# A change to a kernel

A Trainium2 kernel in raw Bass. Each change is traced through the code before it is run; then its result is given, and at the end why.

## The inputs

From the reference program:

~~~python
kernel_name = 'mk_recurrent_d1_jaxref_r2_e43003'
_drawn_inputs = setup_inputs
def setup_inputs(seed: int=0):
    np.random.seed(seed)
    _w = jnp.asarray
    def _L0_attn_setup():
        import jax, jax.numpy as jnp
        import numpy as np
        B, C, L = (64, 256, 2048)
        key = jax.random.key(seed)
        x = jax.random.normal(key, (B, C, L), dtype=jnp.float32)
        return {'x': x}
    _L0_attn_in = _L0_attn_setup()
    def _L0_ffn_setup():
        import jax, jax.numpy as jnp
        import numpy as np
        def sparsemax(z):
            E = z.shape[-1]
            z_sorted = -jnp.sort(-z, axis=-1)
            z_cum = jnp.cumsum(z_sorted, axis=-1)
            k = jnp.arange(1, E + 1, dtype=z.dtype)
            support = 1.0 + k * z_sorted > z_cum
            k_z = jnp.sum(support, axis=-1, keepdims=True)
            tau_sum = jnp.take_along_axis(z_cum, k_z.astype(jnp.int32) - 1, axis=-1)
            tau = (tau_sum - 1.0) / k_z.astype(z.dtype)
            return jnp.maximum(z - tau, 0.0)
        key = jax.random.key(seed)
        ks = jax.random.split(key, 6)
        B, S, D_IN, D_OUT, E, R = (8, 1024, 2048, 2048, 8, 16)
        x = jax.random.normal(ks[0], (B, S, D_IN), dtype=jnp.float32)
        W_base = jax.random.normal(ks[1], (D_OUT, D_IN), dtype=jnp.float32) * D_IN ** (-0.5)
        b_base = jax.random.normal(ks[2], (D_OUT,), dtype=jnp.float32) * 0.01
        W_router = jax.random.normal(ks[3], (E, D_IN), dtype=jnp.float32) * D_IN ** (-0.5)
        b_router = jnp.zeros((E,), dtype=jnp.float32)
        lora_A = jax.random.normal(ks[4], (E, D_IN, R), dtype=jnp.float32) * D_IN ** (-0.5)
        lora_B = jnp.zeros((E, R, D_OUT), dtype=jnp.float32)
        return {'x': x, 'W_base': W_base, 'b_base': b_base, 'W_router': W_router, 'b_router': b_router, 'lora_A': lora_A, 'lora_B': lora_B}
    _L0_ffn_in = _L0_ffn_setup()
    _d = {'L0_attn_x': _L0_attn_in['x'], 'L0_ffn_W_base': _L0_ffn_in['W_base'], 'L0_ffn_b_base': _L0_ffn_in['b_base'], 'L0_ffn_W_router': _L0_ffn_in['W_router'], 'L0_ffn_b_router': _L0_ffn_in['b_router'], 'L0_ffn_lora_A': _L0_ffn_in['lora_A'], 'L0_ffn_lora_B': _L0_ffn_in['lora_B']}
    _x0 = _d['L0_attn_x']
    _d['L0_attn_x'] = jax.random.normal(jax.random.fold_in(jax.random.key(seed), 1), (2, 2048, 2048), dtype=_x0.dtype)
    del _x0
    return _d
def setup_inputs(seed=0):
    import zlib
    import numpy as np
    out = dict(_drawn_inputs(seed))
    spreads = {'L0_ffn_b_router': (0.0, 0.658), 'L0_ffn_lora_B': (0.0, 0.1)}
    factors = {'L0_ffn_b_base': 8.0}
    for name, (base, spread) in spreads.items():
        noise = np.random.default_rng([zlib.crc32(name.encode()), seed]).standard_normal(out[name].shape)
        drawn = base * np.exp(spread * noise) if base else spread * noise
        out[name] = jnp.asarray(drawn.astype(out[name].dtype))
    for name, factor in factors.items():
        out[name] = (out[name] * factor).astype(out[name].dtype)
    return out
~~~

## The kernel

This version passes the check below. Parts that the changes do not touch are left out, as marked.

~~~python
def build(nc, x, W, b_base, Wr, b_router, lora_A, lora_B, out, g_dram):
    from contextlib import ExitStack
    import concourse.bass as bass
    from concourse import mybir
    F32, F16, BF16, U32 = mybir.dt.float32, mybir.dt.float16, mybir.dt.bfloat16, mybir.dt.uint32
    ALU = mybir.AluOpType
    ACT = mybir.ActivationFunctionType
    AX = mybir.AxisListType
    ds = bass.ds
    P = 128
    _, C, L = x.shape
    O = W.shape[0]
    E, _, R = lora_A.shape
    ER = E * R
    KB = L // P
    CH = 512
    NQ = L // CH
    BPQ = CH // P
    HALF = KB // 2
    PAIRS = C // P
    AUG = ER + E
    XS = 2.0 ** 8
    EPS = 1e-5
    AHEAD = 1
    EXP = 1 << 23
    B_PAIRS = 8
    B_STATS = PAIRS // B_PAIRS
    D_STEPS = B_PAIRS
    D_PAIRS = (PAIRS - B_PAIRS) // D_STEPS
    B_TILES = 2 * B_PAIRS
    WT = O // P
    IT_A, IT_R, IT_AT, IT_W = 0, 1, 2, 3
    ITEMS = IT_W + WT
    G_X0 = 0
    G_A = G_X0 + 4
    G_X1 = G_A + 4
    G_AT = G_X1 + 4
    G_W = G_AT + 4
    G_X2 = G_W + 4 * WT
    TB = G_X2 - 4 * 2
    HB = TB - 4
    PX = 8
    xr = x.rearrange("b c l -> (b c) l")
    outr = out.rearrange("b c l -> (b c) l")
    with ExitStack() as ctx:
        def sb(name, shape, dt):
            return ctx.enter_context(nc.sbuf_tensor(name, shape, dt))
        def sem(name):
            return ctx.enter_context(nc.semaphore(name))
# ... lines 50 to 67 left out
        pair_tab = sb("pair_tab", [P, 2, 2, 2], F32)
        bn = sb("bn", [P, 2, NQ, 6], F32)
        mv = sb("mv", [P, 2, 2], F32)
        vare = sb("vare", [P, 2], F32)
# ... lines 72 to 102 left out
        xo = [work[:, (2 + k) * CH:(3 + k) * CH] for k in range(2)]
        na = [work[:, (4 + k) * CH:(5 + k) * CH] for k in range(2)]
        gx = [work[:, (6 + k) * CH:(7 + k) * CH] for k in range(2)]
        ones = sb("ones", [P, P], F32)
        zb = [ctx.enter_context(nc.psum_tensor(f"zb{k}", [P, CH], F32)) for k in range(4)]
        tp = [ctx.enter_context(nc.psum_tensor(f"tp{k}", [P, CH], F32)) for k in range(2)]
        hb = ctx.enter_context(nc.psum_tensor("hb", [P, CH], F32))
        hwb = ctx.enter_context(nc.psum_tensor("hwb", [P, CH], F32))
        dsum = hwb[:, P:P + 2 * KB]
        s_const = sem("s_const")
        s_bias = sem("s_bias")
        s_ident = sem("s_ident")
        s_x0 = sem("s_x0")
        s_item = [sem(f"s_item{k}") for k in range(4)]
        s_ag = sem("s_ag")
        s_l1 = sem("s_l1")
        s_scaled = sem("s_scaled")
        s_at = sem("s_at")
        s_diag = sem("s_diag")
        s_zused = sem("s_zused")
        s_rt = sem("s_rt")
        s_rhi = sem("s_rhi")
        s_row = sem("s_row")
        s_rowu = sem("s_rowu")
        s_var = sem("s_var")
        s_std = sem("s_std")
        s_rstd = sem("s_rstd")
        s_xc = [sem(f"s_xc{k}") for k in range(2)]
        s_xn = sem("s_xn")
        s_tp = sem("s_tp")
        s_hi = sem("s_hi")
        s_lo = sem("s_lo")
        s_h = sem("s_h")
        s_hw = sem("s_hw")
        s_hwtp = sem("s_hwtp")
        s_hwT = sem("s_hwT")
        s_z = sem("s_z")
        s_zb = sem("s_zb")
        s_g = sem("s_g")
        s_gst = [sem(f"s_gst{k}") for k in range(2)]
        s_xp = sem("s_xp")
        s_xnp = sem("s_xnp")
        s_acc0 = sem("s_acc0")
        s_acc = sem("s_acc")
        s_dsum = sem("s_dsum")
        s_d = sem("s_d")
        s_e = sem("s_e")
        s_fin = sem("s_fin")
        s_fl = [sem(f"s_fl{k}") for k in range(2)]
        s_nrm = sem("s_nrm")
        s_out = [sem(f"s_out{k}") for k in range(2)]
        TILES_D = 2 * D_PAIRS
        early = [("early", n, q) for n in range(2) for q in range(NQ)]
        units, per_tile = [], {}
        for t in range(TILES_D):
            share = [early.pop(0) for _ in range(2 * NQ // TILES_D)]
            per_tile[t] = []
            for group in (share[0:2], share[2:3], [("tile", t, 0)], [("tile", t, 1)], share[3:] + [("tile", t, 2)],
                          [("tile", t, 3)]):
                per_tile[t].append(range(len(units), len(units) + len(group)))
                units += group
        assert not early and len(units) == TILES_D * NQ + 2 * NQ
        UNITS = len(units)
        load_count, total = [], [0, 0]
        for k, u in enumerate(units):
            total[k % 2] += 48 if u[0] == "early" else 32
            load_count.append(total[k % 2])
        fin0 = 2
        def tile_of(i, t):
            return B_TILES + TILES_D * i + t, B_PAIRS + D_PAIRS * i + t // 2, t % 2
        def next_of(j, n):
            return (j, 1) if n == 0 else (j + 1, 0)
        def rows(n, j):
            return ds(j * P + n * C, P)
        def cols(q):
            return slice(q * CH, (q + 1) * CH)
        def unit_place(i, u):
            kind, t, q = u
            if kind == "early":
                return t, i, q, None
            T, j, n = tile_of(i, t)
            return n, j, q, T
        block = ctx.enter_context(nc.Block())
        @block.sync
        def _(sp):
            for n in range(2):
                sp.dma_start(raw0[n], xr[rows(n, 0), :]).then_inc(s_x0, 16)
            sp.dma_start(stage[IT_A].rearrange("p (e v) -> p e v", e=E),
                         lora_A.rearrange("e (p k) r -> p e (k r)", p=P)).then_inc(s_item[IT_A], 16)
            sp.dma_start(stage[IT_R][0:E, :], Wr).then_inc(s_item[IT_R], 16)
            def load_chunk(T, j, n, q, group=None):
                if group is not None:
                    sp.wait_ge(s_tp, group + 1)
                sp.dma_start(xc[:, q % 2, :], xr[rows(n, j), cols(q)]).then_inc(s_xc[q % 2], 16)
            def load_w(m):
                k = (IT_W + m) % 4
                sp.dma_start(stage[k], W[m * P:(m + 1) * P, :]).then_inc(s_item[k], 16)
            load_w(0)
            sp.wait_ge(s_ag, 1)
            load_w(1)
            sp.wait_ge(s_rt, 1)
            load_w(2)
            sp.dma_start(b_lora[:, :], lora_B.rearrange("e r o -> (e r) o")).then_inc(s_const, 16)
            sp.dma_start(bias_r[:, :], b_router.rearrange("(a e) -> a e", a=1).to_broadcast([P, E]))\
                .then_inc(s_const, 16)
            for m in range(3, WT):
                sp.wait_ge(s_tp, G_AT + 4 * (m - 2))
                load_w(m)
                if m == 4:
                    sp.dma_start(bias[:, :], b_base.rearrange("(a o) -> a o", a=1).to_broadcast([P, O]))\
                        .then_inc(s_bias, 16)
                    for q in range(2):
                        load_chunk(2, 1, 0, q)
            def load_pair(p, order):
                sp.wait_ge(s_acc, AHEAD + order)
                for n in range(2):
                    sp.dma_start(xp[n], xr[rows(n, p), :]).then_inc(s_xp, 16)
            for n in range(2):
                sp.wait_ge(s_tp, G_X2 - 4 * (2 - n))
                sp.dma_start(xp[n], xr[rows(n, 1), :]).then_inc(s_xp, 16)
            load_chunk(2, 1, 0, 2, G_X2)
            load_chunk(2, 1, 0, 3, G_X2 + 1)
            def load_next(T, i, n, qs):
                nj, nn = next_of(i, n)
                for q in qs:
                    load_chunk(T + 1, nj, nn, q, TB + 4 * (T + 1) + q - 2)
            def early_pair(i, first=False):
                for n in range(2):
                    T = 2 * i + n
                    if first and n == 0:
                        load_next(T, i, n, (0, 1))
                        load_pair(0, 1)
                        load_next(T, i, n, (2, 3))
                        load_pair(2, 2)
                    else:
                        load_pair(B_STATS * i + n, B_STATS * i + n)
                        load_next(T, i, n, range(NQ))
            early_pair(1, first=True)
            with sp.Fori(2, B_PAIRS) as i:
                early_pair(i)
            for k in range(2):
                sp.wait_ge(s_gst[k], AHEAD + 16 * B_TILES * 2)
            def load_unit(i, k, ahead=0):
                n, j, q, _ = unit_place(i, units[k])
                b = k % 2
                down = ahead * P
                sp.dma_start(xa[b], xr[down:, :][rows(n, j), cols(q)]).then_inc(s_fl[b], 16)
                sp.dma_start(xo[b], xr[down:, :][rows(1 - n, j), cols(q)]).then_inc(s_fl[b], 16)
                if units[k][0] == "early":
                    sp.dma_start(gx[b], g_dram[down:, :][ds(j * P + n * B_PAIRS * P, P), cols(q)])\
                        .then_inc(s_fl[b], 16)
            def store_unit(i, k, last):
                n, j, q, _ = unit_place(i, units[k])
                sp.wait_ge(s_fin, fin0 + UNITS * i + k + 1)
                sp.dma_start(outr[rows(n, j), cols(q)], na[k % 2]).then_inc(s_out[k % 2], 16)
                if k + 2 < UNITS:
                    load_unit(i, k + 2)
                elif not last:
                    load_unit(i, k + 2 - UNITS, 1)
            sp.wait_ge(s_fin, fin0)
            load_unit(0, 0)
            load_unit(0, 1)
            def final_step(i, last=False):
                for t in range(TILES_D):
                    T, j, n = tile_of(i, t)
                    nj, nn = next_of(j, n)
                    e0, e1, f0, f1, f2, f3 = per_tile[t]
                    def load_next(q):
                        if last and t == TILES_D - 1:
                            return
                        sp.wait_ge(s_tp, TB + PX + 4 * (T + 1) + q - 1)
                        sp.dma_start(xc[:, q % 2, :], xr[rows(nn, nj), cols(q)]).then_inc(s_xc[q % 2], 16)
                    load_next(2)
                    for k in e0:
                        store_unit(i, k, last)
                    load_next(3)
                    for k in e1:
                        store_unit(i, k, last)
                    for group in (f0, f1, f2, f3):
                        for k in group:
                            store_unit(i, k, last)
            with sp.Fori(0, D_STEPS - 1) as i:
                final_step(i)
            final_step(D_STEPS - 1, last=True)
            for k in range(2):
                sp.wait_ge(s_out[k], AHEAD + 16 * D_STEPS * UNITS // 2)
        @block.gpsimd
        def _(pool):
            nc.gpsimd.memset(ident[:, :], 0.0).then_inc(s_ident, 1)
            nc.gpsimd.memset(ones[:, :], 1.0).then_inc(s_ident, 1)
            nc.gpsimd.memset(one8[:, :], 1.0).then_inc(s_ident, 1)
            for e in range(E):
                nc.gpsimd.memset(kio[:, e:e + 1], float(e + 1)).then_inc(s_ident, 1)
            for s in (s_hw, s_hwT, s_hwtp, s_z, s_acc, *s_gst, *s_out):
                nc.gpsimd.nop().then_inc(s, AHEAD)
            for tab in (mean, rs):
# ... lines 299 to 302 left out
            for n in range(2):
                pool.wait_ge(s_tp, G_X2 - 4 * n)
                nc.gpsimd.memset(acc[n], 0.0).then_inc(s_acc0, 1)
        IDENT = 6 + E
        def item_dst(w, a, m, q):
            if m >= IT_W:
                return w[:, 4 * q:4 * q + 4, (m - IT_W) * P:(m - IT_W + 1) * P]
            return a[:, 4 * q:4 * q + 4, 0:ER]
        def item_group(m):
            return G_AT if m == IT_AT else G_W + 4 * (m - IT_W)
        def x_group(T):
            return (G_X0, G_X1, G_X2)[T]
        @block.scalar
        def _(act):
            def row_sums(m, halves=(0, 1)):
                np_ = E if m == IT_R else P
                if 0 in halves:
                    if m == IT_AT:
                        act.wait_ge(s_at, 1)
                    else:
                        act.wait_ge(s_item[m % 4], 16 * (m // 4 + (m % 4 != IT_AT)))
                for h in halves:
                    part = slice(h * HALF, (h + 1) * HALF)
                    if m == IT_AT:
                        spare = a_lo[:, part, 0:ER]
                    else:
                        at = (m - IT_W if m >= IT_W else WT - 1) * P
                        spare = w_lo[0:np_, part, at:at + P]
                    nc.scalar.activation(spare, stage[m % 4][0:np_, :].rearrange("p (k c) -> p k c", k=KB)[:, part, :],
                                         ACT.Abs, accum_out=l1[0:np_, h, m:m + 1]).then_inc(s_l1, 1)
            def root():
                nc.scalar.activation(std[:, :], vare[:, :], ACT.Sqrt).then_inc(s_std, 1)
            def evacuate(dst, bank, group):
                act.wait_ge(s_tp, group + 1)
                nc.scalar.activation(dst, tp[bank][:, :].rearrange("p (k r) -> p k r", k=4), ACT.Copy)\
                    .then_inc(s_hi, 1)
            def item_hi(m):
                for q in range(4):
                    evacuate(item_dst(w_hi, a_hi, m, q), q % 2, item_group(m) + q)
                    if q % 2 == 1 and m + 2 < ITEMS:
                        row_sums(m + 2, (q // 2,))
            def hi_part(n, q, group):
                evacuate(xt_hi[:, n, 4 * q:4 * q + 4, :], q % 2, group)
            def hwT_out(T, n):
                act.wait_ge(s_hwtp, AHEAD + T + 1)
                nc.scalar.activation(hwT[:, n, :], hwb[0:ER, 0:P], ACT.Copy).then_inc(s_hwT, 1)
            def silu(count, b):
                act.wait_ge(s_zb, count + 1)
                nc.scalar.activation(zs[:, b, :], zs[:, b, :], ACT.Silu).then_inc(s_g, 1)
            def store_g(count, b, n, j, q):
                act.wait_ge(s_g, count + 1)
                act.dma_start(g_dram[ds(j * P + n * B_PAIRS * P, P), cols(q)], zs[:, b, :]).then_inc(s_gst[b], 16)
            act.wait_ge(s_var, 1)
            root()
            row_sums(IT_R)
            act.wait_ge(s_rt, 1)
            nc.scalar.activation(a_hi[:, :, ER:AUG], hb[:, 0:P].rearrange("p (k e) -> p k e", e=E), ACT.Copy)\
                .then_inc(s_rhi, 1)
            for q in range(4):
                hi_part(0, q, G_X0 + q)
            row_sums(IT_W)
            for q in range(4):
                hi_part(1, q, G_X1 + q)
            row_sums(IT_AT)
            item_hi(IT_AT)
            for m in range(IT_W, ITEMS):
                item_hi(m)
                c, place = divmod(m - IT_W - 4, 4)
                if c == 0 and place < 2:
                    hwT_out(place, place)
                if c >= 1 and place < 2:
                    silu(2 * (c - 1) + place, place)
                    store_g(2 * (c - 1) + place, place, place, 0, c - 1)
            def pair_root(p):
                act.wait_ge(s_var, p + 1)
                root()
            def pair_norm(order, scale=r2, offset=std):
                for n in range(2):
                    nc.scalar.activation(xp[n], xp[n], ACT.Identity, scale=scale[:, n:n + 1],
                                         bias=offset[:, n:n + 1]).then_inc(s_xnp, 1)
            pair_root(1)
            for n in range(2):
                silu(4 + n, n)
                store_g(4 + n, n, n, 0, 2)
            act.wait_ge(s_rstd, 2)
            pair_norm(0)
            act.wait_ge(s_z, AHEAD + 7)
            for q in range(4):
                hi_part(0, q, G_X2 + q)
            for n in range(2):
                silu(6 + n, n)
                store_g(6 + n, n, n, 0, 3)
            def early_tile(i, n, first=False, last=False):
                T = 2 * i + n
                p = B_STATS * i + n
                def hi(q):
                    hi_part(1 - n, q, TB + 4 * (T + 1) + q)
                def norm_stats():
                    pair_root(p)
                    act.wait_ge(s_rstd, p + 1)
                    pair_norm(p)
                if first:
                    act.wait_ge(s_z, AHEAD + 4 * T)
                    hi(0)
                    act.wait_ge(s_xp, 64)
                    pair_norm(1, rstd[:, :, 0], nmr[:, :, 0])
                else:
                    norm_stats()
                    act.wait_ge(s_z, AHEAD + 4 * T)
                    hi(0)
                hi(1)
                hwT_out(T, n)
                if last:
                    act.wait_ge(s_d, 1)
                    nc.scalar.activation(ex[:, :], ex[:, :], ACT.Exp).then_inc(s_e, 1)
                hi(2)
                if last:
                    load_ahead(i + 1, n, 0)
                silu(4 * T, 0)
                silu(4 * T + 1, 1)
                store_g(4 * T, 0, n, i, 0)
                store_g(4 * T + 1, 1, n, i, 1)
                hi(3)
                if last:
                    load_ahead(i + 1, n, 1)
                silu(4 * T + 2, 0)
                store_g(4 * T + 2, 0, n, i, 2)
                if first:
                    norm_stats()
                silu(4 * T + 3, 1)
                store_g(4 * T + 3, 1, n, i, 3)
            def load_ahead(j, n, q):
                act.dma_start(xc[:, q, :], xr[rows(n, j), cols(q)]).then_inc(s_xc[q], 16)
            early_tile(1, 0, first=True)
            early_tile(1, 1)
            with act.Fori(2, B_PAIRS - 1) as i:
                for n in range(2):
                    early_tile(i, n)
            early_tile(B_PAIRS - 1, 0)
            early_tile(B_PAIRS - 1, 1, last=True)
            def norm_unit(i, k):
                n, j, q, _ = unit_place(i, units[k])
                b = k % 2
                act.wait_ge(s_fl[b], total[b] * i + load_count[k])
                act.wait_ge(s_out[b], AHEAD + 16 * (UNITS // 2 * i + k // 2))
                f = pair_tab[:, 0 if units[k][0] == "early" else 1]
                nc.scalar.activation(na[b], xa[b], ACT.Identity, scale=f[:, 0, n:n + 1], bias=f[:, 1, n:n + 1])
                nc.scalar.activation(xo[b], xo[b], ACT.Identity, scale=f[:, 0, 1 - n:2 - n],
                                     bias=f[:, 1, 1 - n:2 - n]).then_inc(s_nrm, 1)
            def pair_columns(slot, j):
                act.drain()
                nc.scalar.copy(pair_tab[:, slot, 0, :], rstd[:, :, ds(j, 1)].rearrange("p n a -> p (n a)"))
                nc.scalar.copy(pair_tab[:, slot, 1, :], nmr[:, :, ds(j, 1)].rearrange("p n a -> p (n a)"))
                act.drain()
            def final_step(i, last=False):
                pair_columns(0, i)
                for t in range(TILES_D):
                    T, j, n = tile_of(i, t)
                    if n == 0:
                        pair_columns(1, j)
                    e0, e1, f0, f1, f2, f3 = per_tile[t]
                    def norms(group):
                        for k in group:
                            norm_unit(i, k)
                    def hi(q):
                        if last and t == TILES_D - 1:
                            return
                        hi_part(1 - n, q, TB + PX + 4 * (T + 1) + q)
                        if q >= 2 and not (last and t >= TILES_D - 2):
                            load_ahead(j + 1, n, q - 2)
                    norms(e0)
                    act.wait_ge(s_z, AHEAD + 4 * T)
                    hi(0)
                    norms(e1)
                    hi(1)
                    hwT_out(T, n)
                    norms(f0)
                    silu(4 * T, 0)
                    silu(4 * T + 1, 1)
                    hi(2)
                    norms(f1)
                    hi(3)
                    silu(4 * T + 2, 0)
                    norms(f2)
                    silu(4 * T + 3, 1)
                    norms(f3)
            with act.Fori(0, D_STEPS - 1) as i:
                final_step(i)
            final_step(D_STEPS - 1, last=True)
        @block.vector
        def _(dve):
            v = nc.vector
            def row_stats(src):
                for n in range(2):
                    for q in range(NQ):
                        v.bn_stats(bn[:, n, q, :], src[n][:, cols(q)])
                dve.drain()
                for n in range(2):
                    v.bn_aggr(mv[:, n, :], bn[:, n, :, :])
                dve.drain()
                v.tensor_scalar(vare[:, :], mv[:, :, 1], EPS, None, ALU.add).then_inc(s_var, 1)
            def row_tables(j, count):
                dve.wait_ge(s_std, count)
                v.reciprocal(r2[:, :], std[:, :])
                dve.drain()
                v.scalar_tensor_tensor(out=std[:, :], in0=mv[:, :, 0], scalar=-1.0, in1=r2[:, :],
                                       op0=ALU.mult, op1=ALU.mult)
                v.tensor_copy(mean[:, :, ds(j, 1)].rearrange("p n a -> p (n a)"), mv[:, :, 0])
                v.tensor_scalar(rs[:, :, ds(j, 1)].rearrange("p n a -> p (n a)"), r2[:, :], XS, None, ALU.mult)
                v.tensor_copy(rstd[:, :, ds(j, 1)].rearrange("p n a -> p (n a)"), r2[:, :])
                dve.drain()
                v.tensor_copy(nmr[:, :, ds(j, 1)].rearrange("p n a -> p (n a)"), std[:, :]).then_inc(s_rstd, 1)
            def scale_of(m):
                np_ = E if m == IT_R else P
                one = slice(m, m + 1)
                dve.wait_ge(s_l1, 2 * {IT_R: 1, IT_W: 2, IT_AT: 3}.get(m, m))
                v.tensor_scalar(l1[0:np_, 0, one], l1[0:np_, 0, one], l1[0:np_, 1, one], 2.0 ** -100, ALU.add, ALU.max)
                dve.drain()
                v.tensor_scalar(eb[0:np_, one], l1[0:np_, 0, one].bitcast(U32), 0xFF * EXP, None, ALU.bitwise_and)
                dve.drain()
                v.tensor_scalar(sc[0:np_, one], eb[0:np_, one], -1.0, float((2 * 127 + 14) * EXP), ALU.mult, ALU.add)
                v.tensor_scalar(us[0:np_, one], eb[0:np_, one], float(-(14 + 8) * EXP), None, ALU.add)
                dve.drain()
                v.tensor_scalar(isc[0:np_, one], sc[0:np_, one].bitcast(F32), XS, None, ALU.mult)
            def scale_half(m, h):
                np_ = E if m == IT_R else P
                half = stage[m % 4][0:np_, h * L // 2:(h + 1) * L // 2]
                v.tensor_scalar(half, half, sc[0:np_, m:m + 1].bitcast(F32), None, ALU.mult).then_inc(s_scaled, 1)
            def scale_item(m):
                scale_of(m)
                scale_half(m, 0)
                scale_half(m, 1)
            def norm_raw(n, q):
                v.tensor_scalar(xc[:, q % 2, :], raw0[n][:, cols(q)], mean[:, n, 0:1], rs[:, n, 0:1],
                                ALU.subtract, ALU.mult).then_inc(s_xn, 1)
            def norm_chunk(T, j, n, q):
                dve.wait_ge(s_xc[q % 2], 16 * (2 * (T - 2) + q // 2 + 1))
                v.tensor_scalar(xc[:, q % 2, :], xc[:, q % 2, :], mean[:, n, ds(j, 1)], rs[:, n, ds(j, 1)],
                                ALU.subtract, ALU.mult).then_inc(s_xn, 1)
            def split(dst, hi, bank, count):
                dve.wait_ge(s_hi, count)
                v.tensor_tensor(dst, tp[bank][:, :].rearrange("p (k r) -> p k r", k=4), hi, ALU.subtract)\
                    .then_inc(s_lo, 1)
            def lo_part(n, q, count):
                split(xt_lo[:, n, 4 * q:4 * q + 4, :], xt_hi[:, n, 4 * q:4 * q + 4, :], q % 2, count)
            def item_lo(m, between):
                for q in range(4):
                    split(item_dst(w_lo, a_lo, m, q), item_dst(w_hi, a_hi, m, q), q % 2, item_group(m) + q + 1 - 4)
                    if q < 3 and m + 1 < ITEMS:
                        scale_of(m + 1) if q == 0 else scale_half(m + 1, q - 1)
                    for slot, work_, *args in between:
                        if slot == q:
                            work_(*args)
            def build_diag(slot, columns):
                for a, (col, np_) in enumerate(columns):
                    v.tensor_scalar(slot[0:np_, a * P:a * P + np_], ident[0:np_, 0:np_], col, None, ALU.mult)
                dve.drain()
                v.memset(sp_n[:, :], 0.0).then_inc(s_diag, 1)
            def build_rows(c):
                if c:
                    dve.wait_ge(s_row, 2 * c + 1)
                for k, table in enumerate((us[:, :].bitcast(F32), isc[:, :])):
                    build_diag(diag[k], [(table[:, IT_W + 4 * c + a:IT_W + 4 * c + a + 1], P) for a in range(4)])
            def read_rows(c):
                dve.wait_ge(s_row, 2 * c + 2)
                v.tensor_copy(unscale[:, cols(c)], hwb[:, :]).then_inc(s_rowu, 1)
                dve.wait_ge(s_row, 2 * c + 3)
                v.tensor_tensor(b_lora[:, cols(c)], b_lora[:, cols(c)], hb[:, :], ALU.mult).then_inc(s_rowu, 1)
# ... lines 571 to 608 left out
            def mix_h(T):
                dve.wait_ge(s_h, T + 1)
                dve.wait_ge(s_hwtp, AHEAD + T)
                v.tensor_tensor(haug[:, :], hb[:, 0:AUG], unscale_aug[:, :], ALU.mult)
                dve.drain()
                v.tensor_tensor(sp_z[:, :], haug[:, ER:AUG], bias_r[:, :], ALU.add)
                dve.drain()
                v.max(sp_s[:, :], sp_z[:, :])
                dve.drain()
                v.tensor_tensor_scan(sp_c[:, :], one8[:, :], sp_s[:, :], 0.0, ALU.mult, ALU.add)
                v.tensor_tensor(sp_k[:, :], sp_s[:, :], kio[:, :], ALU.mult)
                dve.drain()
                v.scalar_tensor_tensor(out=sp_u[:, :], in0=sp_k[:, :], scalar=1.0, in1=sp_c[:, :],
                                       op0=ALU.add, op1=ALU.is_gt, accum_out=sp_n[:, 0:1])
                dve.drain()
                v.scalar_tensor_tensor(out=sp_v[:, :], in0=sp_s[:, :], scalar=1.0, in1=sp_u[:, :],
                                       op0=ALU.mult, op1=ALU.mult, accum_out=sp_n[:, 1:2])
                v.reciprocal(sp_n[:, 2:3], sp_n[:, 0:1])
                dve.drain()
                v.tensor_scalar(sp_n[:, 3:4], sp_n[:, 1:2], -1.0, sp_n[:, 2:3], ALU.add, ALU.mult)
                dve.drain()
                v.tensor_scalar(sp_w[:, :], sp_z[:, :], sp_n[:, 3:4], 0.0, ALU.subtract, ALU.max)
                dve.drain()
                v.tensor_tensor(hw[:, :].rearrange("p (e r) -> p e r", e=E),
                                haug[:, 0:ER].rearrange("p (e r) -> p e r", e=E),
                                sp_w[:, :].rearrange("p (e a) -> p e a", a=1).to_broadcast([P, E, R]),
                                ALU.mult).then_inc(s_hw, 1)
            def z_out(chunks):
                for count, bank, q, b in chunks:
                    dve.wait_ge(s_z, AHEAD + count + 1)
                    v.tensor_tensor(zs[:, b, :], zb[bank][:, :], unscale[:, cols(q)], ALU.mult).then_inc(s_zused, 1)
                dve.drain()
                for count, bank, q, b in chunks:
                    v.tensor_tensor(zs[:, b, :], zs[:, b, :], bias[:, cols(q)], ALU.add).then_inc(s_zb, 1)
            def first_z_out(c, n):
                if c == 0 and n == 0:
                    dve.wait_ge(s_bias, 16)
                if c:
                    dve.wait_ge(s_gst[n], AHEAD + 16 * c)
                z_out([(2 * c + n, 2 * (c % 2) + n, c, n)])
            def g_stored(T, q):
                dve.wait_ge(s_gst[q % 2], AHEAD + 16 * (2 * T + q // 2))
            dve.wait_ge(s_const, 32)
            for m in range(IT_W, ITEMS):
                c, place = divmod(m - IT_W - 4, 4)
                between = []
                if c == 0 and place < 2:
                    between.append((1, mix_h, place))
                if c >= 1 and place < 2:
                    between.append((1, first_z_out, c - 1, place))
                if place == 2:
                    between.append((3, build_rows, c + 1))
                if place == 3:
                    between.append((3, read_rows, c + 1))
                item_lo(m, between)
            def pair_stats(p, order):
                dve.wait_ge(s_xp, 32 * order + 32)
                row_stats(xp)
                row_tables(p, p + 1)
            def pair_sums(order, half):
                part = slice(half * 1024, half * 1024 + 1024)
                if half == 0:
                    dve.wait_ge(s_xnp, 2 * order + 2)
                v.tensor_tensor(dtmp, xp[1][:, part], xp[0][:, part], ALU.subtract)
                dve.drain()
                v.tensor_tensor(xp[0][:, part], xp[0][:, part], dtmp, ALU.mult)
                v.tensor_tensor(xp[1][:, part], xp[1][:, part], dtmp, ALU.mult)
                dve.drain()
                v.tensor_tensor(acc[0][:, part], acc[0][:, part], xp[0][:, part], ALU.add)
                last = v.tensor_tensor(acc[1][:, part], acc[1][:, part], xp[1][:, part], ALU.subtract)
                if half == 1:
                    dve.drain()
                    v.memset(sp_v[:, :], 0.0).then_inc(s_acc, 1)
            pair_stats(1, 0)
            dve.drain()
            norm_chunk(2, 1, 0, 0)
            norm_chunk(2, 1, 0, 1)
            first_z_out(2, 0)
            first_z_out(2, 1)
            dve.wait_ge(s_acc0, 2)
            pair_sums(0, 0)
            lo_part(0, 0, HB + 4 * 2 + 1)
            norm_chunk(2, 1, 0, 2)
            lo_part(0, 1, HB + 4 * 2 + 2)
            norm_chunk(2, 1, 0, 3)
            pair_sums(0, 1)
            lo_part(0, 2, HB + 4 * 2 + 3)
            lo_part(0, 3, HB + 4 * 2 + 4)
            first_z_out(3, 0)
            first_z_out(3, 1)
            def exponents():
                dve.wait_ge(s_dsum, 1)
                v.tensor_scalar(dcol[:, :], dsum, float(C) ** -0.5, None, ALU.mult)
                dve.drain()
                v.tensor_scalar(ex[:, 0:2 * KB], dcol[:, :], 0.0, -1.0, ALU.max, ALU.mult)
                dve.drain()
                v.tensor_tensor(ex[:, 2 * KB:4 * KB], dcol[:, :], ex[:, 0:2 * KB], ALU.add).then_inc(s_d, 1)
            def p_columns():
                dve.wait_ge(s_e, 1)
                v.tensor_tensor(dcol[:, :], ex[:, 0:2 * KB], ex[:, 2 * KB:4 * KB], ALU.add)
                dve.drain()
                v.reciprocal(dcol[:, :], dcol[:, :])
                dve.drain()
                v.tensor_tensor(dcol[:, :], dcol[:, :], ex[:, 2 * KB:4 * KB], ALU.mult)
                dve.drain()
            def p_row(g):
                dve.wait_ge(s_tp, TB + 4 * (B_TILES + 1) + g + 1)
                v.tensor_copy(prow[g // NQ][:, cols(g % NQ)], tp[g % 2][:, :]).then_inc(s_lo, 1)
            def p_rows():
                for g in range(2 * NQ):
                    if g >= 2:
                        p_row(g - 2)
                    for a in range(BPQ):
                        v.tensor_scalar(diag[g % 2][:, a * P:(a + 1) * P], ident[:, :],
                                        dcol[:, BPQ * g + a:BPQ * g + a + 1], None, ALU.mult)
                    dve.drain()
                    v.memset(sp_n[:, :], 0.0).then_inc(s_diag, 1)
                p_row(2 * NQ - 2)
                p_row(2 * NQ - 1)
                dve.drain()
                v.memset(sp_n[:, :], 0.0).then_inc(s_fin, fin0)
                dve.drain()
            def early_tile(i, n, first=False, last=False):
                T = 2 * i + n
                nj, nn = next_of(i, n)
                p = B_STATS * i + n
                order = 1 if first else p
                def lo(q):
                    lo_part(nn, q, HB + 4 * (T + 1) + q + 1)
                mix_h(T)
                norm_chunk(T + 1, nj, nn, 0)
                norm_chunk(T + 1, nj, nn, 1)
                if not first:
                    pair_stats(p, p)
                    dve.drain()
                    pair_sums(order, 0)
                lo(0)
                norm_chunk(T + 1, nj, nn, 2)
                if first:
                    pair_sums(order, 0)
                pair_sums(order, 1)
                lo(1)
                norm_chunk(T + 1, nj, nn, 3)
                if last:
                    exponents()
                lo(2)
                if last:
                    p_columns()
                g_stored(T, 0)
                g_stored(T, 1)
                z_out([(4 * T, 0, 0, 0), (4 * T + 1, 1, 1, 1)])
                lo(3)
                if last:
                    p_rows()
                    for q in range(2):
                        norm_chunk(T + 2, i + 1, n, q)
                g_stored(T, 2)
                z_out([(4 * T + 2, 2, 2, 0)])
                if first:
                    pair_stats(p, p)
                    dve.drain()
                    pair_sums(p, 0)
                    pair_sums(p, 1)
                g_stored(T, 3)
                z_out([(4 * T + 3, 3, 3, 1)])
            early_tile(1, 0, first=True)
            early_tile(1, 1)
            with dve.Fori(2, B_PAIRS - 1) as i:
                for n in range(2):
                    early_tile(i, n)
            early_tile(B_PAIRS - 1, 0)
            early_tile(B_PAIRS - 1, 1, last=True)
            def finish(i, k):
                kind, _t, _q = units[k]
                n, j, q, T = unit_place(i, units[k])
                b = k % 2
                dve.wait_ge(s_nrm, UNITS * i + k + 1)
                v.tensor_tensor(xo[b], xo[b], na[b], ALU.subtract)
                dve.drain()
                v.tensor_tensor(xo[b], xo[b], prow[n][:, cols(q)], ALU.mult)
                dve.drain()
                v.scalar_tensor_tensor(out=na[b], in0=na[b], scalar=2.0, in1=xo[b], op0=ALU.mult, op1=ALU.add)
                dve.drain()
                if kind == "tile":
                    dve.wait_ge(s_g, 4 * T + q + 1)
                v.tensor_tensor(na[b], na[b], gx[b] if kind == "early" else zs[:, q % 2, :], ALU.mult)
                dve.drain()
                v.tensor_tensor(na[b], na[b], xa[b], ALU.add).then_inc(s_fin, 1)
            def final_step(i, last=False):
                for t in range(TILES_D):
                    T, j, n = tile_of(i, t)
                    nj, nn = next_of(j, n)
                    e0, e1, f0, f1, f2, f3 = per_tile[t]
                    def finishes(group):
                        for k in group:
                            finish(i, k)
                    def next_lo(q):
                        if last and t == TILES_D - 1:
                            return
                        lo_part(nn, q, HB + 4 * (T + 1) + q + 1)
                        if q < 2:
                            norm_chunk(T + 1, nj, nn, q + 2)
                    def norm_ahead(q):
                        if not (last and t >= TILES_D - 2):
                            norm_chunk(T + 2, j + 1, n, q)
                    mix_h(T)
                    finishes(e0)
                    next_lo(0)
                    finishes(e1)
                    next_lo(1)
                    z_out([(4 * T, 0, 0, 0), (4 * T + 1, 1, 1, 1)])
                    finishes(f0)
                    next_lo(2)
                    finishes(f1)
                    next_lo(3)
                    z_out([(4 * T + 2, 2, 2, 0)])
                    norm_ahead(0)
                    finishes(f2)
                    norm_ahead(1)
                    z_out([(4 * T + 3, 3, 3, 1)])
                    finishes(f3)
            with dve.Fori(0, D_STEPS - 1) as i:
                final_step(i)
            final_step(D_STEPS - 1, last=True)
        @block.tensor
        def _(pe):
            mm = nc.tensor.matmul
            def transpose_group(bank, src, group):
                if not isinstance(group, int) or group >= 2:
                    pe.wait_ge(s_lo, group - 1)
                for a in range(4):
                    last = nc.tensor.transpose(tp[bank][:, a * P:(a + 1) * P], src[:, a * P:(a + 1) * P], ident[:, :])
                last.then_inc(s_tp, 1)
            def transpose_chunk(T, q, group):
                pe.wait_ge(s_xn, 4 * T + q + 1)
                transpose_group(q % 2, xc[:, q % 2, :], group)
            def passes(n, k):
                return ((xt_hi[:, n, k, :], 0), (xt_hi[:, n, k, :], 1), (xt_lo[:, n, k, :], 0))
            def hidden(n):
                for k in range(KB):
                    for a, (lhs, w) in enumerate(passes(n, k)):
                        last = mm(hb[:, 0:AUG], lhs, (a_hi, a_lo)[w][:, k, :], start=(k == 0 and a == 0),
                                  stop=(k == KB - 1 and a == 2))
                last.then_inc(s_h, 1)
            def base(bank, n, c, ks):
                for k in ks:
                    for a, (lhs, w) in enumerate(passes(n, k)):
                        mm(zb[bank][:, :], lhs, (w_hi, w_lo)[w][:, k, cols(c)], start=(k == 0 and a == 0), stop=False)
            def lora(bank, n, c):
                mm(zb[bank][:, :], hwT[:, n, :], b_lora[:, cols(c)], start=False, stop=True).then_inc(s_z, 1)
            def transpose_hw(T):
                pe.wait_ge(s_hw, AHEAD + T + 1)
                pe.wait_ge(s_hwT, AHEAD + T)
                nc.tensor.transpose(hwb[0:ER, 0:P], hw[:, :], ident[:, :]).then_inc(s_hwtp, 1)
            def item_group_pe(m, q):
                if q == 0:
                    pe.wait_ge(s_scaled, 4 if m == IT_AT else 2 * (m - IT_W + 3))
                transpose_group(q % 2, stage[m % 4][:, 4 * q * P:4 * (q + 1) * P], item_group(m) + q)
            def make_rows(c):
                for k, bank in enumerate((hwb, hb)):
                    pe.wait_ge(s_diag, 2 + 2 * c + k)
                    mm(bank[:, :], ones[:, :], diag[k], start=True, stop=True).then_inc(s_row, 1)
# ... lines 871 to 895 left out
            hidden(0)
            for c in range(NQ - 1):
                banks = [2 * (c % 2) + n for n in range(2)]
                if c == 2:
# ... lines 900 to 913 left out
                for n in range(2):
                    lora(banks[n], n, c)
            pe.wait_ge(s_rowu, 2 + 2 * NQ)
            pe.wait_ge(s_zused, 4)
            base(2, 0, 3, range(KB))
            lora(2, 0, 3)
            for q in range(4):
                transpose_chunk(2, q, G_X2 + q)
                base(3, 1, 3, range(4 * q, 4 * q + 4))
            lora(3, 1, 3)
            def tile(T, n, px, sums=False, last=False):
                def next_chunk(q):
                    if not last:
                        transpose_chunk(T + 1, q, TB + px + 4 * (T + 1) + q)
                def bank_free(c):
                    pe.wait_ge(s_zused, 4 * T + c - 3)
                pe.wait_ge(s_lo, TB + px + 4 * T + 4)
                pe.wait_ge(s_hw, AHEAD + T)
                hidden(n)
# ... lines 933 to 956 left out
                for k in range(KB):
                    base(3, n, 3, [k])
                    if sums and k % 2 == 1:
                        g = k // 2
                        pe.wait_ge(s_diag, 1 + 2 * NQ + g + 1)
                        pe.wait_ge(s_lo, TB + 4 * (B_TILES + 1) + g - 1)
                        mm(tp[g % 2][:, :], ones[:, :], diag[g % 2], start=True, stop=True).then_inc(s_tp, 1)
                lora(3, n, 3)
            with pe.Fori(1, B_PAIRS - 1) as i:
                for n in range(2):
                    tile(2 * i + n, n, 0)
            tile(B_TILES - 2, 0, 0)
            tile(B_TILES - 1, 1, 0, sums=True)
            with pe.Fori(0, D_STEPS - 1) as i:
                for t in range(TILES_D):
                    T, _j, n = tile_of(i, t)
                    tile(T, n, PX)
            for t in range(TILES_D):
                T, _j, n = tile_of(D_STEPS - 1, t)
                tile(T, n, PX, last=(t == TILES_D - 1))
def kernel(L0_attn_x, L0_ffn_W_base, L0_ffn_b_base, L0_ffn_W_router, L0_ffn_b_router, L0_ffn_lora_A, L0_ffn_lora_B):
    import numpy as np
    import concourse.bacc as bacc
    from concourse import mybir
    from concourse.bass_utils import run_bass_kernel_spmd
# ... lines 982 to 987 left out
    args = [nc.dram_tensor(k, a.shape, mybir.dt.from_np(a.dtype), kind="ExternalInput").ap() for k, a in ins.items()]
    shape = ins["in_x"].shape
    out = nc.dram_tensor("out_0", shape, mybir.dt.float32, kind="ExternalOutput").ap()
    g_dram = nc.dram_tensor("g_early", (shape[1], shape[2]), mybir.dt.float32, kind="Internal").ap()
# ... lines 992 to 995 left out
~~~

## The check

Each version is built for the chip and then run in the instruction-level simulator with its race detector on. The run must end, and the outputs must be finite and agree with the reference within bounds. A version can fail by a data race, a semaphore race, a deadlock, NaN or inf, wrong values, a read of memory that it has not written, or a refusal by the build. The simulator fills memory that was never written with NaN and refuses most reads of bytes that still belong to an earlier tile. The race detector takes semaphore waits and drains, with what follows from them, as order. Queue order serves between TensorE's matmuls and transposes, except in the row-tile case below; on another engine it does not order a compute instruction's write after an earlier compute instruction's read, whatever the distance. It also counts as data races, when nothing orders them, two engines on one PSUM bank and 32-partition quadrant, reads included; two matmuls from different row tiles of one tiling mode into one bank and quadrant; and two Pool instructions in which different Q7 cores both read or both write the same 16 partitions, the cores being counted from each operand's start partition. A wait on an engine's compute instruction covers its earlier compute instructions. Most reads of SBUF or PSUM bytes last written under another tensor's name are refused, padding included.

## Change 1, to the kernel above

~~~diff
--- before.py
+++ after.py
@@ -157,7 +157,7 @@
         for t in range(TILES_D):
             share = [early.pop(0) for _ in range(2 * NQ // TILES_D)]
             per_tile[t] = []
-            for group in (share[0:2], share[2:3], [("tile", t, 0)], [("tile", t, 1)], share[3:] + [("tile", t, 2)],
+            for group in (share[0:2], share[2:4], [("tile", t, 0)], [("tile", t, 1)], share[4:] + [("tile", t, 2)],
                           [("tile", t, 3)]):
                 per_tile[t].append(range(len(units), len(units) + len(group)))
                 units += group
@@ -222,22 +222,29 @@
                 sp.dma_start(xp[n], xr[rows(n, 1), :]).then_inc(s_xp, 16)
             load_chunk(2, 1, 0, 2, G_X2)
             load_chunk(2, 1, 0, 3, G_X2 + 1)
-            def load_next(T, i, n, qs):
+            def load_rest(T, i, n):
                 nj, nn = next_of(i, n)
-                for q in qs:
+                for q in (2, 3):
                     load_chunk(T + 1, nj, nn, q, TB + 4 * (T + 1) + q - 2)
+            def load_ahead(T, j, n):
+                for q in range(2):
+                    load_chunk(T + 2, j, n, q, TB + 4 * (T + 1) + q + 2)
+            for q in range(2):
+                load_chunk(3, 1, 1, q, G_X2 + q + 2)
             def early_pair(i, first=False):
                 for n in range(2):
                     T = 2 * i + n
                     if first and n == 0:
-                        load_next(T, i, n, (0, 1))
                         load_pair(0, 1)
-                        load_next(T, i, n, (2, 3))
+                        load_rest(T, i, n)
                         load_pair(2, 2)
                     else:
                         load_pair(B_STATS * i + n, B_STATS * i + n)
-                        load_next(T, i, n, range(NQ))
+                        load_rest(T, i, n)
+                    load_ahead(T, i + 1, n)
             early_pair(1, first=True)
+            with sp.Fori(2, B_PAIRS) as i:
+                early_pair(i)
             with sp.Fori(2, B_PAIRS) as i:
                 early_pair(i)
             for k in range(2):
@@ -381,11 +388,11 @@
                     nc.scalar.activation(xp[n], xp[n], ACT.Identity, scale=scale[:, n:n + 1],
                                          bias=offset[:, n:n + 1]).then_inc(s_xnp, 1)
             pair_root(1)
+            act.wait_ge(s_rstd, 2)
+            pair_norm(0)
             for n in range(2):
                 silu(4 + n, n)
                 store_g(4 + n, n, n, 0, 2)
-            act.wait_ge(s_rstd, 2)
-            pair_norm(0)
             act.wait_ge(s_z, AHEAD + 7)
             for q in range(4):
                 hi_part(0, q, G_X2 + q)
@@ -416,15 +423,11 @@
                     act.wait_ge(s_d, 1)
                     nc.scalar.activation(ex[:, :], ex[:, :], ACT.Exp).then_inc(s_e, 1)
                 hi(2)
-                if last:
-                    load_ahead(i + 1, n, 0)
                 silu(4 * T, 0)
                 silu(4 * T + 1, 1)
                 store_g(4 * T, 0, n, i, 0)
                 store_g(4 * T + 1, 1, n, i, 1)
                 hi(3)
-                if last:
-                    load_ahead(i + 1, n, 1)
                 silu(4 * T + 2, 0)
                 store_g(4 * T + 2, 0, n, i, 2)
                 if first:
@@ -685,17 +688,19 @@
             norm_chunk(2, 1, 0, 1)
             first_z_out(2, 0)
             first_z_out(2, 1)
-            dve.wait_ge(s_acc0, 2)
-            pair_sums(0, 0)
             lo_part(0, 0, HB + 4 * 2 + 1)
             norm_chunk(2, 1, 0, 2)
             lo_part(0, 1, HB + 4 * 2 + 2)
             norm_chunk(2, 1, 0, 3)
-            pair_sums(0, 1)
             lo_part(0, 2, HB + 4 * 2 + 3)
             lo_part(0, 3, HB + 4 * 2 + 4)
             first_z_out(3, 0)
+            dve.wait_ge(s_acc0, 2)
+            pair_sums(0, 0)
+            norm_chunk(3, 1, 1, 0)
+            norm_chunk(3, 1, 1, 1)
             first_z_out(3, 1)
+            pair_sums(0, 1)
             def exponents():
                 dve.wait_ge(s_dsum, 1)
                 v.tensor_scalar(dcol[:, :], dsum, float(C) ** -0.5, None, ALU.mult)
@@ -736,8 +741,6 @@
                 def lo(q):
                     lo_part(nn, q, HB + 4 * (T + 1) + q + 1)
                 mix_h(T)
-                norm_chunk(T + 1, nj, nn, 0)
-                norm_chunk(T + 1, nj, nn, 1)
                 if not first:
                     pair_stats(p, p)
                     dve.drain()
@@ -760,13 +763,14 @@
                 lo(3)
                 if last:
                     p_rows()
-                    for q in range(2):
-                        norm_chunk(T + 2, i + 1, n, q)
-                g_stored(T, 2)
-                z_out([(4 * T + 2, 2, 2, 0)])
                 if first:
                     pair_stats(p, p)
                     dve.drain()
+                norm_chunk(T + 2, i + 1, n, 0)
+                g_stored(T, 2)
+                z_out([(4 * T + 2, 2, 2, 0)])
+                norm_chunk(T + 2, i + 1, n, 1)
+                if first:
                     pair_sums(p, 0)
                     pair_sums(p, 1)
                 g_stored(T, 3)
~~~

### Trace

1. Hunks in order.
- Unit table: the second early group becomes `share[2:4]`, and the fifth becomes `share[4:] + tile 2`.
- Sync: `load_next` is split into `load_rest` (q 2, 3) and `load_ahead` (q 0, 1 of tile T+2). Prologue loads for tile 3 are added. A second `with sp.Fori(2, B_PAIRS)` is added. Touches xc, xp, s_xc, s_xp, s_tp, s_acc.
- Scalar: `pair_norm(0)` moves ahead of the silu(4+n) pair. The two `load_ahead` calls in the last early tile go.
- Vector prologue: `pair_sums(0, ·)` moves later, and `norm_chunk(3,1,1,0/1)` are added.
- Vector `early_tile`: norms of chunks 0 and 1 move from the start for T+1 to the end for T+2, in every tile.

2. Unit table. C = 2048, so PAIRS = 16, D_PAIRS = 1, TILES_D = 2 and each share has 4 entries. The groups are now 2, 2, 1, 1, 1, 1, as `share[4:]` is empty. UNITS is still 16, and the assertion holds. `load_count` is built from the same list, alternating parity. Could e1 with two units starve? Units 2 and 3 are loaded by `store_unit(i, 0)` and `store_unit(i, 1)`, both in e0 and both before `load_next(3)`. That load waits for the s_tp of chunk 1, whose transpose needs the s_lo of a group two earlier, in the previous tile. Neither depends on e1. All three engines read `per_tile`, so they agree. This closes.

3. Scalar move. `pair_norm(0)` needs s_rstd ≥ 2, which comes from `pair_stats(1, 0)`. On Vector that stands before `first_z_out(2, ·)`, so no z result is needed first. `row_tables` waits for the std root, which is `pair_root(1)`, still earlier on Scalar. No cycle.

4. Vector prologue. `norm_chunk(3,1,1,0)` waits s_xc[0] ≥ 16*(2*1+0+1) = 48. Loads on parity 0 are tile 2 q0, tile 2 q2 and tile 3 q0, so 48 is met. The tile 3 q0 load waits s_tp ≥ G_X2+3, and q1 waits G_X2+4. Those are transposes of tile 2 chunks 2 and 3, which need the norms of those chunks and the s_lo of splits 0 and 1. All of these precede the new norms on Vector. Does sync reach these loads before a blocking s_acc wait? They come before `early_pair(1, first=True)`, so yes. `load_pair(0, 1)` then waits s_acc ≥ 2, given by `pair_sums(0, 1)` at the end of the prologue. `first_z_out(3,0)` waits for s_gst from the stores that Scalar issues after `pair_norm(0)`, which also closes.

5. First early tile, T = 2. Sync runs `load_pair(0,1)`, then `load_rest` for tile 3 with waits s_tp ≥ G_X2+5 and +6 (TB + 12 = G_X2 + 4), then `load_pair(2,2)` on s_acc ≥ 3, then `load_ahead(2, 2, 0)` for tile 4 with waits G_X2+7 and +8. Vector does lo(0), norm 2, pair sums of order 1, lo(1), norm 3, and so on. `pair_stats(2,2)` comes before `norm_chunk(4, 2, 0, 0)`, and its load is issued first on sync too. No cycle.

6. Middle tile, T = 4. `load_pair(4,4)` waits s_acc ≥ 5, given in T = 3. `load_rest` puts tile 5 chunks 2 and 3 after the transposes of its chunks 0 and 1. `load_ahead(4, 3, 0)` loads tile 6 chunks 0 and 1 after the transposes of tile 5 chunks 2 and 3. Every xc refill thus waits for a transpose that consumed the buffer.

7. Last tile of the first loop, T = 15, i = 7, n = 1. `load_ahead(15, 8, 1)` loads tile 17 chunk 0 into xc[0] after s_tp ≥ TB+67, and chunk 1 into xc[1] after TB+68. Tiles 2 to 16 give 30 loads on parity 0 and this is the 31st, so s_xc[0] heads to 496. Vector's `norm_chunk(17, 8, 1, 0)` waits 16*(2*15+1) = 496. The removed Scalar loads for tile 17 are replaced by this one. With a single loop the counts agree.

8. The loop, however, now appears twice. After the added line `with sp.Fori(2, B_PAIRS) as i: early_pair(i)` the old loop follows unchanged. Sync therefore runs i = 2..7 again. Could its waits hold it? Second pass, i = 2, n = 0: `load_pair(4,4)` waits s_acc ≥ 5, already at least 16. `load_rest(4, 2, 0)` waits s_tp ≥ TB+21, long passed by TB+68. Nothing blocks.

9. Is the repeated xp load already a conflict? Transpose group TB+67 waits for s_lo ≥ TB+66, which is reached by lo(1) of T = 15, standing after `pair_sums(15, 1)` on Vector. Sync saw s_tp ≥ TB+68, so the use of pair 15 is ordered before this write. The first repeated `load_pair(4,4)` has no proven conflict here; what else may alias xp is left out.

10. Next, `load_chunk(5, ..., 2, ...)` starts `dma_start(xc[:, 0, :], ...)`. The previous write to xc[0] is the load of tile 17 chunk 0 in step 7. Does anything order the two? Sync never waits for s_xc, and the s_tp wait is for an old value. The Trainium skill, in its DMA bandwidth and descriptors page, says that two DMAs on the same engine or queue are not ordered in their writes, and that only the completion semaphore orders them. So two DMA writes to xc[0] are unordered. The new write is also unordered with `norm_chunk(17, 8, 1, 0)`, which reads and rewrites xc[0] on Vector. xc[1] has the same conflict, and then `load_ahead` of the second pass overwrites both again. `load_pair(5,5)` writes xp again with no wait for the transfer of pair 4.

11. Semaphores. s_xc[0] gains increments beyond 496, so the wait for 496 can be met by a mixture of the tile 17 load and the repeated load. That is also a semaphore fault, but it rests on the same overlapping transfers, and their memory writes come before their completion increments. Later s_xc waits pass early, so values would be wrong as well. No hang follows, as every wait is for at least a value and the counts only rise.

12. Left-out lines (partly left out: kernel, tile) do not bear on this: the sync block is printed in full. The rest of the change closes by the counts in steps 2 to 7. The repeated loop fails on every schedule, because its waits name past values. The first fault met is the unordered second DMA into xc[0] against the tile 17 load and its norm. A semaphore race report on s_xc is the nearest alternative. Forecast: a data race.

Verdict before the run: it fails with a data race (chance of passing: 3 in 100).

### Result

The version deadlocked.

~~~text
DeadlockException: Deadlock detected!
simulate(): machine quiescent with 7 timeline(s) still parked — deadlock:
  Core 0: ACT waits for DVE, DVE waits for ACT.
  The program has branches, so an instruction said to be still to come may never run.
  Core 0: ACT is stuck at I-1034 (Activation, kernel.py:358): s_zb (Sem132) is 10 and must be >= 11. DVE I-2377 (TensorTensor, kernel.py:645) would add 1, but comes 13 instructions after I-2362, where DVE is stuck; 37 more instructions would add to it.
  Core 0: DVE is stuck at I-2362 (Reciprocal, kernel.py:509): s_std (Sem119) is 2 and must be >= 3. ACT I-1038 (Activation, kernel.py:341) would add 1, but comes 3 instructions after I-1034, where ACT is stuck; 5 more instructions would add to it.
  Core 0: PL is stuck at I-7167 (EventSemaphore, just after kernel.py:312): barrier_Pool_Activation_PE_DVE_SP_gather (Sem96) is 0 and must be >= 4. ACT I-7158 (Drain, just after kernel.py:453) would add 1, but comes 324 instructions after I-1034, where ACT is stuck; 3 more instructions would add to it.
  Core 0: SP is stuck at I-119 (DMACopy, kernel.py:219): s_acc (Sem139) is 3 and must be >= 4. DVE I-2396 (Memset, kernel.py:684) would add 1, but comes 30 instructions after I-2362, where DVE is stuck; 5 more instructions would add to it.
  Core 0: PE is stuck at I-5181 (RegisterAlu, just before kernel.py:844): s_xn (Sem123) is 16 and must be >= 17. DVE I-2372 (TensorScalarPtr, kernel.py:543) would add 1, but comes 9 instructions after I-2362, where DVE is stuck; 31 more instructions would add to it.
~~~

## Trying a fix

ACT is stuck in `silu` with `s_zb` at 10 and 11 needed; DVE is stuck at the reciprocal of `row_tables` with `s_std` at 2 and 3 needed. In the first early tile, T = 2, the change puts `pair_stats(2, 2)` before `z_out` of count 10. Scalar still runs `silu(10, 0)` before `norm_stats()`, whose root raises `s_std` to 3, so each waits for the other. The stats must stay early on Vector: `norm_chunk(4, 2, 0, 0)` reads the mean and scale of pair 2. The repair therefore moves Scalar's `norm_stats()` ahead of that silu. SP, PE and Pool are held up behind this pair. The repeated sync loop of steps 8 to 11, not reached yet, overwrites `xc` and goes too.

~~~diff
--- before.py
+++ after.py
@@ -246,6 +246,4 @@
             with sp.Fori(2, B_PAIRS) as i:
                 early_pair(i)
-            with sp.Fori(2, B_PAIRS) as i:
-                early_pair(i)
             for k in range(2):
                 sp.wait_ge(s_gst[k], AHEAD + 16 * B_TILES * 2)
@@ -429,8 +427,8 @@
                 store_g(4 * T + 1, 1, n, i, 1)
                 hi(3)
+                if first:
+                    norm_stats()
                 silu(4 * T + 2, 0)
                 store_g(4 * T + 2, 0, n, i, 2)
-                if first:
-                    norm_stats()
                 silu(4 * T + 3, 1)
                 store_g(4 * T + 3, 1, n, i, 3)
~~~

Scalar now gives the root right after `hi(3)`, and Vector reaches `pair_stats(2, 2)` right after `lo(3)`. The load of pair 2 needs only the sums of pair 1, and `g_stored(2, 2)` needs a store issued before `hi(3)`, so no new cycle appears. With one loop, the load of tile 17 is the 31st on `s_xc[0]`, which matches 496. The remaining risk is a race in the left-out lines or an alias of a scratch tensor. Chance of passing: 87 in 100.

The patched version passed the check.

The run confirms the cure of the crossed wait; the patched version was not run on a chip. In the first trip `silu(4 * T + 2, 0)` and its store now stand behind the normalising of pair 2. Vector's stats and norm together after that `z_out` should also break the cycle (not run), so the stats "must stay early" only with respect to that norm. "needs only the sums of pair 1" is false: `s_acc` at 3 also takes pair 0's, and on sync the load stands behind the `s_tp` waits of `load_rest`. Removing the loop was not tested alone.

## Why change 1 failed

The deciding rule is in the code: each engine meets its own waits in program order, so two increments that each stand behind the wait for the other never come. Before the change Vector ran that `z_out` ahead of `pair_stats`, which made Scalar's order safe. The Trainium skill, in its TensorE page, calls the Scalar and Vector queues strict FIFO, so a chip would likely hang too (not run).

The trace in hindsight. Step 5 went wrong. It says "`pair_stats(2,2)` comes before `norm_chunk(4, 2, 0, 0)`, and its load is issued first on sync too. No cycle." Only Vector and sync were compared. The needed root on Scalar was assumed to be free, though step 3 had made that very check for `pair_root(1)`.

Step 1 lists the moved norms but leaves out that the first tile's `pair_stats(p, p)` now stands before the `z_out` of chunk 10, which is the move that matters. Step 12 inherits the error of step 5: it closes the rest by the counts of steps 2 to 7. The counts in step 7 are right, but counts that agree do not show that the increments can be reached. Step 12 also ranks the repeated loop first; sync stops at `load_pair(3, 3)` in `early_pair(1, first=True)`, before either loop, so "fails on every schedule" and the forecast of a data race are false.

The doubled loop of steps 8 to 11 is a likely second fault, with unordered writes of `xc` and `xp`, which no run reached. The patched version removes it.

To carry over. When a change moves a step that waits for another engine across one that this engine gives to it, write both engines' orders side by side for that trip, the special first trip included, and check that the two awaited increments do not each stand behind the wait for the other. A cycle may also pass through a third engine.
